# A change to a kernel

A Trainium2 kernel in raw Bass. Each change is traced through the code before it is run; then its result is given, and at the end why.

## The kernel

This version passes the check below. Parts that the changes do not touch are left out, as marked.

~~~python
import numpy as np
import concourse.bass as bass
from concourse import mybir
from concourse.alu_op_type import AluOpType as ALU
F32 = mybir.dt.float32
BF16 = mybir.dt.bfloat16
F16 = mybir.dt.float16
FP8 = mybir.dt.float8e4
U8 = mybir.dt.uint8
ACT = mybir.ActivationFunctionType
AX = mybir.AxisListType
P = 128
B, SEQ, C = 2, 512, 128
TILES = B * SEQ // P
TPB = SEQ // P
KEYS, KPAD = 154, 160
KREM = KPAD - P
CTX = 96
NE = 16
LN_EPS = 1e-5
LOWEST = -1e30
MASKED_ROW = 1e29
HEADS = [16, 16, 4, 16]
DIM = [64, 64, 32, 8]
UNITS = [h // 4 for h in HEADS]
UNIT0 = [TILES * sum(UNITS[:l]) for l in range(4)]
SCALE = [1.0 / float(np.sqrt(np.float32(d))) for d in DIM]
# ... lines 28 to 31 left out
    at = 0
    for name, n in items:
        table[name] = (at, n)
# ... lines 35 to 53 left out
def build(nc, x, w128, w96, rows, mask, cf32, cbf, out):
# ... lines 55 to 60 left out
    X = sb("X", [P, TILES, C])
# ... lines 62 to 68 left out
    tg = sb("tg", [P, 8])
    bo_tg = sb("bo_tg", [P, 4, C])
    half = sb("half", [P, 1])
    G = [sb(f"G{s}", [P, B, 16, KEYS]) for s in range(2)]
    VOM = [sb(f"VOM{s}", [P, B, 16, C]) for s in range(2)]
    VOR = [sb(f"VOR{s}", [P, B, 4, C]) for s in range(2)]
    WOM = sb("WOM", [P, 4 * C])
    V3S = sb("V3S", [P, B, 2, C])
    KT = sb("KT", [P, 2, B, KPAD])
    VT = sb("VT", [P, 3, B, KPAD])
# ... lines 79 to 82 left out
    xn = sb("xn", [P, 2, C])
    st6f = sb("st6f", [P, 2, 6])
    mvf = sb("mvf", [P, 2, 2])
    vef = sb("vef", [P, 2, 1])
    rstdf = sb("rstdf", [P, 2, 1])
    xf = sb("xf", [P, 2, C])
    xT = sb("xT", [P, 2, C])
    qT = sb("qT", [P, 2, C])
# ... lines 91 to 104 left out
    YT = sb("YT", [P, B, 1 + SEQ])
# ... lines 106 to 122 left out
    psum = nc.alloc_psum_tensor("psum", [P, 8, 512], F32)
    bank = [psum[:, i, :] for i in range(8)]
    def w(name, n=None, off=0):
        at, size = W128[name]
        at += GROUP_SHIFT[max(i for i in range(4) if at >= GROUP_AT[i])]
        return w128_sb[:, at + off:at + off + (size if n is None else n)]
    def wc(name, n=None, off=0):
        at, size = W96[name]
        return w96_sb[0:CTX, at + off:at + off + (size if n is None else n)]
    at = W96["wk0"][0]
    ys, PC, PCT, ge = (w96_sb[:, at + i * 2 * SEQ:at + (i + 1) * 2 * SEQ].rearrange("p (s n) -> p s n", s=2) for i in range(4))
    def row(name):
        at, size = ROWS[name]
        return rows_sb[:, at:at + size]
    ident = cf_sb[:, 0:P]
# ... lines 138 to 160 left out
    S = {n: sem(n) for n in names}
    def ln_index(l, t, second=False):
        return [0, 8, 24, 32][l] + (2 * t + second if l == 1 else t)
# ... lines 164 to 167 left out
    def pool_ln(pool, n):
        pool.wait_ge(S["mvs"], n + 1)
        pool.tensor_scalar(ve[:, n % 2, :], mv[:, n % 2, 1:2], LN_EPS, 1.0, ALU.add, ALU.mult).then_inc(S["ves"], 1)
        pool.wait_ge(S["ves"], n + 1)
        pool.tensor_tensor(rstd[:, n % 2, :], ve[:, n % 2, :], half[:, :], ALU.pow).then_inc(S["rstds"], 1)
    def dve_ln_apply(dve, n, src, dst):
        dve.wait_ge(S["rstds"], n + 1)
        dve.tensor_scalar(dst, src, mv[:, n % 2, 0:1], rstd[:, n % 2, :], ALU.subtract, ALU.mult).then_inc(S["lnout"], 1)
    def dve_f_stats(dve, l, t):
        n = TILES * l + t
        if l == 0:
            dve.wait_ge(S["xupd"], 2 + t + 1)
        else:
            dve.wait_ge(S["xupd"], XUPD[l] + t + 3)
        dve.bn_stats(st6f[:, n % 2, :], X[:, t, :]).then_inc(S["fstats"], 1)
        dve.wait_ge(S["fstats"], n + 1)
        dve.bn_aggr(mvf[:, n % 2, :], st6f[:, n % 2, :]).then_inc(S["fmvs"], 1)
    def pool_f_ln(pool, l, t):
        n = TILES * l + t
        pool.wait_ge(S["fmvs"], n + 1)
        pool.tensor_scalar(vef[:, n % 2, :], mvf[:, n % 2, 1:2], LN_EPS, 1.0, ALU.add, ALU.mult).then_inc(S["fves"], 1)
        pool.wait_ge(S["fves"], n + 1)
        pool.tensor_tensor(rstdf[:, n % 2, :], vef[:, n % 2, :], half[:, :], ALU.pow).then_inc(S["frstds"], 1)
# ... lines 191 to 198 left out
        dve.tensor_scalar(xf[:, n % 2, :], X[:, t, :], mvf[:, n % 2, 0:1], rstdf[:, n % 2, :], ALU.subtract, ALU.mult).then_inc(S["flnout"], 1)
    bank6_read = [(S["vom_sb"], 16)]
    def bank6(pe, sem_name, count):
        pe.wait_ge(*bank6_read[0])
        bank6_read[0] = (S[sem_name], count)
# ... lines 204 to 315 left out
    def dve_pre16(dve):
# ... lines 317 to 322 left out
        for n in range(2 * HEAD2):
# ... lines 324 to 327 left out
            for j in range(2):
                last = dve.tensor_copy(VOM[l][:, :, 2 * blk + j, :], bank[4 + 2 * j][:, 0:B * C].rearrange("p (b c) -> p b c", b=B))
# ... lines 330 to 335 left out
    def pe_pre1_kv(pe, l):
# ... lines 337 to 350 left out
        for b in range(B):
            for j in range(4):
                mm = pe.matmul(bank[3][32 * j:32 * j + 32, (2 * b + 1) * C:(2 * b + 2) * C], wc("ctx", KREM, b * KPAD + P), wc("wv3"),
                               start=True, stop=True)
        mm.then_inc(S["kv_psum"], 1)
    def pe_pre1_unit(pe, l, k):
# ... lines 357 to 365 left out
        for j in range(4):
            mm = pe.matmul(bank[3][32 * j:32 * j + 32, 0:C], VT[:, n % 2, b, P:KPAD], WOM[:, j * C:(j + 1) * C], start=True, stop=True)
        mm.then_inc(S["vo_psum"], 1)
    def act_pre1_kv(act, l):
        n = KV0[l]
        act.wait_ge(S["kv_psum"], n + 1)
        bias = w("bk3") if l == 3 else 0.0
        act.activation(KT[:, n % 2, :, :], bank[2][:, 0:B * KPAD].rearrange("p (b k) -> p b k", b=B), ACT.Identity,
                       bias=bias).then_inc(S["kt_sb"], 1)
# ... lines 375 to 390 left out
    def pool_pre1_g2(pool):
        n = KV0[2]
        pool.wait_ge(S["kt_sb"], n + 1)
        for b in range(B):
            last = pool.tensor_tensor(G[0][:, b, 0:4, :], KT[:, n % 2, b, 0:KEYS].unsqueeze(1).to_broadcast([P, 4, KEYS]),
                                      hm2.unsqueeze(2).to_broadcast([P, 4, KEYS]), ALU.mult)
        last.then_inc(S["g_sb"], 1)
    K3 = [G[1][:, b, 0:8, :] for b in range(B)]
# ... lines 399 to 401 left out
    def pool_pre1_3(pool):
# ... lines 403 to 409 left out
        for b in range(B):
            last = pool.tensor_tensor(V3[b], V3S[:, b, 0, :].rearrange("p (r d) -> p r d", r=4).unsqueeze(2).to_broadcast([P, 4, 4, 32]),
# ... lines 412 to 414 left out
        for b in range(B):
            pool.tensor_tensor(K3R[b].rearrange("p (j k) -> p j k", j=4)[:, :, 0:KEYS - P],
                               K3[b][:, 0:4, P:KEYS], K3[b][:, 4:8, P:KEYS], ALU.add)
            last = pool.tensor_tensor(V3R[b], V3S[:, b, 1, :].rearrange("p (r d) -> p r d", r=4),
# ... lines 419 to 426 left out
    def pe_scores(pe, l, t, g):
# ... lines 428 to 437 left out
        for i in range(2):
            dst = sview(u)[i][:, 0:2 * KEYS]
            h = 4 * g + 2 * i
            mm = pe.matmul(dst, lhs, G[l % 2][:, t // TPB, h:h + 2, :], start=True, stop=(l != 1))
            if l == 1:
                mm = pe.matmul(dst, identb, maskb[:, t % TPB, :].unsqueeze(1).to_broadcast([P, 2, KEYS]),
                               start=False, stop=True)
        mm.then_inc(S["scores"], 1)
    def dve_max(dve, l, t, g):
# ... lines 447 to 449 left out
        last = dve.tensor_reduce((nmr if l == 1 else nm)[:, u % 2, :].rearrange("p (i h) -> p i h", i=2),
                                 psum[:, 2 * (u % 2):2 * (u % 2) + 2, 0:2 * KEYS].rearrange("p i (h k) -> p i h k", h=2), AX.X, ALU.max, negate=True)
        if l == 1:
            last.then_inc(S["rawmax"], 1)
            dve.wait_ge(S["rawmax"], u - UNIT0[1] + 1)
            last = dve.tensor_scalar(nm[:, u % 2, :], nmr[:, u % 2, :], MASKED_ROW, None, ALU.min)
        last.then_inc(S["negmax"], 1)
    def act_exp(act, l, t, g, half):
# ... lines 458 to 462 left out
        for j in (2 * half, 2 * half + 1):
            a = act.activation(E[:, u % 2, j, 0:KEYS], sview(u)[j // 2][:, (j % 2) * KEYS:(j % 2 + 1) * KEYS], ACT.Exp,
                               bias=nm[:, u % 2, j:j + 1], accum_out=rs[:, u % 2, j:j + 1])
# ... lines 466 to 505 left out
    def pool_xbias(pool, l, t):
        n = ln_index(l, t)
        pool.wait_ge(S["lnout"], n + 1)
        if l == 0 and t == 0:
            pool.wait_ge(S["botg_ready"], 4)
        pool.tensor_tensor(X[:, t, :], X[:, t, :], bo_tg[:, l, :], ALU.add).then_inc(S["xbias"], 1)
# ... lines 512 to 523 left out
    def dve_a_stats(dve, l, t):
        if xready(l, t):
            dve.wait_ge(S["f0_upd"] if l == 1 else S["xupd"], xready(l, t))
        elif t == 0:
            dve.wait_ge(in_x, 16)
        dve_ln_stats(dve, ln_index(l, t), X[:, t, :])
    def dve_a_apply(dve, l, t):
        n = ln_index(l, t)
        a = TILES * l + t
        dve.wait_ge(S["xt_psum"], a + 1)
        dve_ln_apply(dve, n, X[:, t, :], xn[:, t % 2, :])
        if l == 1:
            dve.wait_ge(S["lnout"], n + 1)
            dve_ln_stats(dve, n + 1, xn[:, t % 2, :])
# ... lines 538 to 593 left out
    bq_s = sb("bq_s", [P, 1])
    table = sb("table", [P, 1])
    def prepare(eng, kind, layers, i):
        per = UNITS[layers[0]]
        for p in ([i % 4] if per == 4 else (3, 2, 1, 0)):
            at, tile = divmod(i // 4 + 1 if per == 4 else i + 5 - p, TILES)
            if 0 <= at < len(layers):
                l = layers[at]
                if kind == "dve":
                    (dve_a_stats, dve_a_apply, dve_a_apply2, nothing)[p](eng, l, tile)
                if kind == "pool" and p == 0:
                    pool_a(eng, l, tile)
                if l == 2 and p == 3 and tile >= 2:
                    continue
                if kind == "pe":
                    ((nothing, nothing, nothing, pe_xT) if l == 1 else (nothing, nothing, pe_xT, pe_q))[p](eng, l, tile)
                if kind == "act":
                    ((nothing, nothing, nothing, act_xT) if l == 1 else (nothing, nothing, act_xT, act_q))[p](eng, l, tile)
# ... lines 612 to 658 left out
        at = GATE[(l, b)]
# ... lines 660 to 751 left out
    def pe_y(pe, l, t):
        k = TILES * (l - 1) + t
        pe.wait_ge(S["flnout"], TILES * l + t + 1)
        bank6(pe, "y_sb", k + 1)
        pe.transpose(bank[6][:, 0:P], xf[:, t % 2, :], ident).then_inc(S["y_psum"], 1)
    def act_y(act, l, t):
        k = TILES * (l - 1) + t
        b, i = divmod(t, TPB)
        act.wait_ge(S["y_psum"], k + 1)
        act.activation(YT[:, b, 1 + i * P:1 + (i + 1) * P], bank[6][:, 0:P], ACT.Copy).then_inc(S["y_sb"], 1)
        if l == 1:
            if k >= 1:
                act.wait_ge(S["sq"], k)
            act.activation(ub[:, 0, :], xf[:, t % 2, :], ACT.Square, accum_out=ss[:, b, i, :]).then_inc(S["sq"], 1)
# ... lines 766 to 768 left out
    def pe_logits(pe, l, b):
# ... lines 770 to 775 left out
        for i in range(TPB):
            mm = pe.matmul(bank[6][:, i * NE:(i + 1) * NE], YT[:, b, 1 + i * P:1 + (i + 1) * P], weights, start=True, stop=True)
        mm.then_inc(S["lg_psum"], 1)
    GATE_READ = [1, 14, 28, 34]
    def dve_split(dve, m):
# ... lines 781 to 786 left out
        dve.tensor_tensor(left[:, :, :], src, parts[0], ALU.subtract).then_inc(S["t3_step"], 1)
# ... lines 788 to 790 left out
        dve.tensor_tensor(parts[2], left[:, :, :], parts[1], ALU.subtract).then_inc(S["rw_ready"], 1)
    rwT_psum = bank[6][0:96, 0:SEQ // 2].bitcast(BF16)
    def pe_rwT(pe, m):
        pe.wait_ge(S["rw_ready"], m + 1)
        bank6(pe, "rwt_sb", m + 1)
        for i in range(TPB):
            mm = pe.transpose(rwT_psum[:, i * P:(i + 1) * P], RW3[:, m % 2, i, :], identb)
        mm.then_inc(S["rwt_psum"], 1)
    T3_READ = [0, 0, 2 * NE + 8, 2 * NE + 16]
    def act_rwT(act, m):
# ... lines 801 to 803 left out
        act.activation(T3[:, m % 2, :], rwT_psum, ACT.Copy).then_inc(S["rwt_sb"], 1)
# ... lines 805 to 810 left out
    def gate_links(dve, at):
        step = [at]
        def link(ins):
            step[0] += 1
            ins.then_inc(S["gate"], 1)
            dve.wait_ge(S["gate"], step[0])
        return link
    def dve_gate1a(dve, b, part):
        link = gate_links(dve, 13 * b + (0, 3, 6)[part])
        lg, _, rp, fb, hard = (gt[i][:, :, :] for i in range(5))
# ... lines 821 to 828 left out
        if part == 1:
            for i in range(TPB):
                last = dve.max(m8[:, i, :], gt[0][:, i, :])
            link(last)
            link(dve.tensor_copy(mr[:, :, 0:2], m8[:, :, 0:2]))
            for i in range(TPB):
                last = dve.match_replace(gt[2][:, i, :], mr[:, i, :], gt[0][:, i, :], -3e38)
# ... lines 836 to 842 left out
    def dve_gate1b(dve, b):
# ... lines 844 to 848 left out
        dve.reciprocal(col[2][:, :, :], col[1][:, :, :]).then_inc(S["cr"], 1)
# ... lines 850 to 852 left out
    def act_gate1(act, b):
        act.wait_ge(S["gate"], 13 * b + 3)
        act.activation(gt[1][:, :, :], gt[6][:, :, :], ACT.Exp).then_inc(S["gate_act"], 1)
# ... lines 856 to 880 left out
    weighted = [ys[:, 0, :], ys[:, 1, :], ge[:, 0, :], ge[:, 1, :]]
    def pe_f1_qkv(pe, b):
# ... lines 883 to 885 left out
        for e in range(NE):
# ... lines 887 to 898 left out
            if e % 2:
                if b and e == 1:
                    pe.wait_ge(S["vt1_sb"], b)
                for i in range(2):
                    mm = pe.matmul(bank[5][64 * i:64 * i + 64, :], w("v", 64, 64 * (e - 1 + i)), weighted[(r - 1 + i) % 4],
                                   start=(e == 1), stop=(e == NE - 1))
                mm.then_inc(S["qkv_psum"], 1)
# ... lines 906 to 909 left out
    def dve_f1_qkv(dve, b):
        if b == 0:
            dve.tensor_tensor(stack, ident[:, 0:64], ident[:, 64:128], ALU.add).then_inc(S["stack"], 1)
        for e in range(NE):
# ... lines 914 to 917 left out
            dve.tensor_tensor(weighted[r % 4], YT[:, b, 1:], rbank(r)[:, :], ALU.mult).then_inc(S["ys_ready"], 1)
# ... lines 919 to 928 left out
    def act_f1_qkv(act, b):
# ... lines 930 to 938 left out
        act.activation(q1[:, :], bank[4][0:64, :], ACT.Copy, scale=0.125).then_inc(S["q1_sb"], 1)
        act.activation(vT, bank[5][:, :], ACT.Copy).then_inc(S["vt1_sb"], 1)
    def pe_f1_slot(pe, b, s):
        if s == 0:
# ... lines 943 to 946 left out
            for i in range(TPB):
                mm = pe.matmul(bank[1][:, 64 * i:64 * i + 64], vT[:, i * P:(i + 1) * P], stack, start=True, stop=True)
            mm.then_inc(S["v_psum"], 1)
        if 0 <= s - 3 < TPB:
            pe_f1_turn(pe, b, s - 3)
        if 0 <= s - 2 < TPB:
# ... lines 953 to 957 left out
            for j in range(i + 1):
                mm = pe.matmul(bank[7][:, 0:64], PCT[:, k % 2, j * P:(j + 1) * P], v1[:, j, :], start=(j == 0), stop=(j == i))
            mm.then_inc(S["ca_psum"], 1)
        if 0 <= s - 1 < TPB:
# ... lines 962 to 968 left out
            for j in range(i + 1):
                mm = pe.transpose(bank[1][:, j * P:(j + 1) * P], PC[:, k % 2, j * P:(j + 1) * P], ident)
            mm.then_inc(S["ct_psum"], 1)
# ... lines 972 to 979 left out
    def pe_f1_turn(pe, b, i):
        k = TPB * b + i
        pe.wait_ge(S["adup_ready"], k + 1)
        bank6(pe, "at_sb", k + 1)
        pe.transpose(bank[6][:, 0:P], adup[:, :, :], ident).then_inc(S["at_psum"], 1)
    def dve_f1_slot(dve, b, s):
# ... lines 986 to 990 left out
        if 0 <= s - 2 < TPB:
# ... lines 992 to 994 left out
            dve.reciprocal(col[2][:, i, :], col[1][:, i, :]).then_inc(S["cr"], 1)
# ... lines 996 to 1001 left out
        if s < TPB:
            k = TPB * b + s
            dve.wait_ge(S["cs"], k + 1)
            dve.tensor_reduce(col[3][:, s, :], bank[0][:, 0:(s + 1) * P], AX.X, ALU.max, negate=True).then_inc(S["cmax"], 1)
    def act_f1_slot(act, b, s):
        if 0 <= s - 3 < TPB:
            i = s - 3
            act.wait_ge(S["at_psum"], TPB * b + i + 1)
            act.activation(aT[b][:, i * P:(i + 1) * P], bank[6][:, 0:P], ACT.Copy).then_inc(S["at_sb"], 1)
        if 0 <= s - 1 < TPB:
# ... lines 1012 to 1016 left out
            act.activation(PCT[:, k % 2, 0:(i + 1) * P], bank[1][:, 0:(i + 1) * P], ACT.Copy).then_inc(S["ct_sb"], 1)
        if s < TPB:
# ... lines 1019 to 1022 left out
            act.activation(PC[:, k % 2, 0:(s + 1) * P], bank[0][:, 0:(s + 1) * P], ACT.Exp, bias=col[3][:, s, :],
# ... lines 1024 to 1053 left out
    def pe_f1_out(pe, o):
        b, e = divmod(o, 8)
# ... lines 1056 to 1064 left out
        for i in range(TPB):
            mm = pe.matmul(bank[5 - b][:, i * C:(i + 1) * C], ys[:, o % 2, i * P:(i + 1) * P], w("o", 128, 128 * e),
                           start=(e == 0 and i == 0), stop=(e == 7), skip_group_check=True)
        mm.then_inc(S["o_psum"], 1)
    def dve_f1_out(dve, o):
        b, e = divmod(o, 8)
# ... lines 1071 to 1078 left out
        dve.tensor_tensor(ys[:, o % 2, :], aT[b], rbank(r)[:, :], ALU.mult).then_inc(S["ys_ready"], 1)
# ... lines 1080 to 1082 left out
    def dve_xupd_batch(dve, b, gate, src=5):
        dve.scalar_tensor_tensor(X[:, TPB * b:TPB * (b + 1), :], bank[src][:, :].rearrange("p (t c) -> p t c", t=TPB),
                                 tg[:, gate:gate + 1], X[:, TPB * b:TPB * (b + 1), :], ALU.mult, ALU.add).then_inc(S["xupd"], 1)
    def dve_gate2a(dve, b):
# ... lines 1087 to 1090 left out
        link(dve.tensor_reduce(col[0][:, :, 0], lgp, AX.X, ALU.max))
        link(dve.tensor_tensor(gt[0][:, :, :], lgp, col[0][:, :, :].to_broadcast([P, TPB, NE]), ALU.subtract))
    def dve_gate2b(dve, b, part):
        m = 2 + b
        link = gate_links(dve, 26 + 6 * b + (2, 4)[part])
        if part == 0:
            dve.wait_ge(S["gate_act"], m + 1)
            link(dve.tensor_reduce(col[1][:, :, 0], gt[1][:, :, :], AX.X, ALU.add))
            dve.reciprocal(col[2][:, :, :], col[1][:, :, :]).then_inc(S["cr"], 1)
            dve.wait_ge(S["cr"], 10 + b + 1)
            link(dve.tensor_tensor(gt[2][:, :, :], gt[1][:, :, :], col[2][:, :, :].to_broadcast([P, TPB, NE]), ALU.mult))
        if part == 1:
            for i in range(TPB):
                last = dve.max(m8[:, i, :], gt[2][:, i, :])
            link(last)
            link(dve.tensor_copy(mr[:, :, 0:4], m8[:, :, 0:4]))
            for i in range(TPB):
                last = dve.match_replace(gt[3][:, i, :], mr[:, i, :], gt[2][:, i, :], 0.0)
            last.then_inc(S["cnorm"], 1)
            dve.wait_ge(S["cnorm"], b + 1)
            dve.tensor_tensor(RW[b][:, :, :], gt[2][:, :, :], gt[3][:, :, :], ALU.subtract).then_inc(S["rw"], 1)
            dve_split(dve, m)
    def act_gate2(act, b):
        act.wait_ge(S["gate"], 26 + 6 * b + 2)
        act.activation(gt[1][:, :, :], gt[0][:, :, :], ACT.Exp).then_inc(S["gate_act"], 1)
    R2 = OUT1 + 16
    NUP = 9
    def a2_tail(eng, kind):
        if kind == "pe":
            pe_y(eng, 2, 3)
# ... lines 1121 to 1123 left out
            pe_y(eng, 2, 4)
            pe_pv(eng, 2, 7, 0)
        if kind == "act":
            act_y(eng, 2, 3)
            act_pt(eng, 2, 7, 0)
            act_gate2(eng, 0)
            act_y(eng, 2, 4)
            eng.activation(table[:, :], half[:, :], ACT.Gelu)
        if kind == "dve":
            dve_xupd(eng, 2, 5)
            dve_f_stats(eng, 2, 5)
# ... lines 1135 to 1139 left out
            dve_f_stats(eng, 2, 6)
            dve_f_apply(eng, 2, 5)
            dve_xupd(eng, 2, 7)
            dve_f_stats(eng, 2, 7)
            dve_f_apply(eng, 2, 6)
        if kind == "pool":
            for t in (5, 6, 7):
                pool_f_ln(eng, 2, t)
    def f2_side(eng, kind, n):
        if n < 3:
            if kind == "pe":
                pe_y(eng, 2, 5 + n)
            if kind == "act":
                act_y(eng, 2, 5 + n)
# ... lines 1154 to 1169 left out
        first3(eng, kind, *divmod(n, NUP))
    NF2 = B * NUP
    up_bank = [bank[0], bank[1], bank[4]]
    up_out = [ge[:, 0, :], ge[:, 1, :], PCT[:, 0, :]]
# ... lines 1174 to 1178 left out
    def pe_f2(pe):
        def up(n):
            b, k = divmod(n, NUP)
            if n >= 3:
                pe.wait_ge(S["gelu_ready"], n - 2)
            if k == 0:
                pe.wait_ge(S["y_sb"], TILES + TPB * (b + 1))
            pe.matmul(up_bank[n % 3][:, :], w("up", 128, 128 * k), YT[:, b, 1:], start=True, stop=True).then_inc(S["up_psum"], 1)
        def down(n):
            b, k = divmod(n, NUP)
            if k == 0:
                pe.wait_ge(S["gelu_ready"], n + 1)
                if b:
                    pe.wait_ge(S["xupd"], XDONE["a2"])
                src = up_out[n % 3]
            else:
                pe.wait_ge(S["ys_ready"], r2(n) + 1)
                src = ys[:, q2(n) % 2, :]
            for i in range(TPB):
                mm = pe.matmul(down_bank[b][:, i * C:(i + 1) * C], src[:, i * P:(i + 1) * P], w("down", 128, 128 * k),
                               start=(k == 0 and i == 0), stop=(k == NUP - 1), skip_group_check=True)
            mm.then_inc(S["o_psum"], 1)
# ... lines 1201 to 1203 left out
        for n in range(NF2):
            if n + 2 < NF2:
                up(n + 2)
            b, k = divmod(n + 1, NUP)
# ... lines 1208 to 1227 left out
    def dve_f2(dve):
        def weigh(n):
# ... lines 1230 to 1234 left out
            dve.tensor_tensor(ys[:, q2(n) % 2, :], up_out[n % 3], rbank(r2(n))[:, :], ALU.mult).then_inc(S["ys_ready"], 1)
# ... lines 1236 to 1242 left out
    nm3 = sb("nm3", [P, 2, 16])
    P3 = VOM[0][:, :, :, :].rearrange("p b h c -> p b (h c)")
    P3R = VOR[0][:, :, :, :].rearrange("p b h c -> p b (h c)")
    nhl = [NR[:, i, :, :].rearrange("p h k -> p (h k)").bitcast(BF16)[:, 0:P] for i in range(2)]
# ... lines 1247 to 1289 stand in the diff
            pe.wait_ge(S["xupd"], BASE3)
        else:
            pe.wait_ge(S["ex3"], 3 * t)
        for j in range(4):
            for r in range(4):
                pe.matmul(bank[2 + r][:, j * P:(j + 1) * P], K3[t // TPB][row4[r], 4 * (r % 2) + j, 0:P], qT[row4[r], t % 2, :], start=True, stop=False)
            for r in range(4):
                mm = pe.matmul(bank[2 + r][:, j * P:(j + 1) * P], selm[row4[r], j * P:(j + 1) * P], mT[t % 2][row4[r], :], start=False, stop=True)
        mm.then_inc(S["st_psum"], 1)
    def pe_sr(pe, t):
        pe.wait_ge(S["ex3"], 3 * t + 2)
        for r in range(4):
            pe.matmul(bank[2 + r][:, 0:P], K3R[t // TPB][row4[r], :], qT[row4[r], t % 2, :], start=True, stop=False)
        for r in range(4):
            mm = pe.matmul(bank[2 + r][:, 0:P], selm[row4[r], 4 * P:5 * P], mT[t % 2][row4[r], :], start=False, stop=True)
        mm.then_inc(S["sr_psum"], 1)
    def act_st(act, t):
        act.wait_ge(S["st_psum"], t + 1)
        if t >= 2:
            act.wait_ge(S["pv3"], 2 * t - 2)
        for i in range(2):
            act.activation(P3[:, t % 2, 8 * i * P:8 * (i + 1) * P], psum[:, 2 + 2 * i:4 + 2 * i, :].rearrange("p b q -> p (b q)"),
                           ACT.Exp).then_inc(S["ex3"], 1)
# ... lines 1313 to 1321 stand in the diff
        for j in range(4):
            for r in range(4):
                lhs = V3[b][:, r, j, :] if part == 0 else colmask[:, 32 * j:32 * j + 32]
                pe.matmul(o[row4[r], :], lhs, P3[:, t % 2, (4 * r + j) * P:(4 * r + j + 1) * P], start=(j == 0), stop=False)
# ... lines 1326 to 1350 stand in the diff
        pool.wait_ge(S["y_sb"], 2 * TILES + t + 1)
        if t >= 2:
            pool.wait_ge(S["f3_rk"], t - 1)
        before, now = YT[:, b, i * P:(i + 1) * P], YT[:, b, 1 + i * P:1 + (i + 1) * P]
        step, part = PC[:, t % 2, 0:C], PC[:, t % 2, C:3 * C].rearrange("p (m q) -> p m q", m=2)
        pool.tensor_tensor(step, now, before, ALU.subtract).then_inc(S["f3_a"], 1)
        pool.wait_ge(S["f3_a"], 2 * t + 1)
        pool.tensor_tensor(part, step.unsqueeze(1).to_broadcast([P, 2, C]), mu2.unsqueeze(2).to_broadcast([P, 2, C]), ALU.mult).then_inc(S["f3_a"], 1)
# ... lines 1359 to 1458 stand in the diff
            def load(i):
                at, to, shift = GROUP_AT[i], GROUP_AT[i + 1], GROUP_SHIFT[i]
                sp.dma_start(w128_sb[:, at + shift:to + shift], w128[:, at:to]).then_inc(in_w[i], 16)
            def load96(i, *spans):
# ... lines 1463 to 1476 left out
            sp.dma_start(X[:, :, :], x.rearrange("b (t p) c -> p (b t) c", p=P)).then_inc(in_x, 16)
# ... lines 1478 to 1483 left out
            for upto in (TPB, TILES - 1, TILES):
                sp.wait_ge(S["f3_upd"], upto)
                sp.dma_start(out.rearrange("b (t p) c -> p (b t) c", p=P)[:, done:upto, :], X[:, done:upto, :]).then_inc(out_done, 16)
# ... lines 1487 to 1489 left out
        def _(pool):
            pool.memset(half[:, :], -0.5)
# ... lines 1492 to 1494 left out
            pool.memset(YT[:, :, 0:1], 0.0)
# ... lines 1496 to 1500 left out
            pool_pre1_3(pool)
            for o in range(8, 16):
                first2(pool, "pool", o)
            attention([2], pool, "pool", -1, 1)
# ... lines 1505 to 1511 stand in the diff
            act.dma_start(cf_sb[:, :], cf32).then_inc(in_c, 16)
            act.dma_start(mask_u8[:, :, :], mask.rearrange("(t p) k -> p t k", p=P)).then_inc(in_mask, 16)
            act.sem_inc(S["exps"], 2)
# ... lines 1515 to 1518 left out
            for b in range(B):
                act_f1_qkv(act, b)
            f1_second(act, "act")
# ... lines 1522 to 1528 stand in the diff
            dve.sem_inc(S["xupd"], 2)
            dve_pre16(dve)
            dve.wait_ge(S["setup_pool"], 1)
            attention([0, 1], dve, "dve", -2, 4)
            for b in range(B):
                dve_f1_qkv(dve, b)
                if b == 0:
                    dve.wait_ge(in_w[3], 16)
                    dve.tensor_scalar(bq_s[:, :], w("bq3"), SCALE[3], None, ALU.mult)
            f1_second(dve, "dve")
            dve.memset(mr[:, :, :], -1.0)
# ... lines 1540 to 1546 stand in the diff
            pe.sem_inc(S["pv"], 2)
            pe.sem_inc(S["xt_psum"], 2)
            pe_pre16(pe)
            pe.wait_ge(in_c, 32)
            attention([0, 1], pe, "pe", -4, 4)
            for b in range(B):
                pe_f1_qkv(pe, b)
            f1_second(pe, "pe")
# ... lines 1555 to 1561 stand in the diff
    up = np.concatenate([f("L2_ffn_shared_up"), f("L2_ffn_routed_up")]).reshape(18 * 64, C)
    down = np.concatenate([f("L2_ffn_shared_down"), f("L2_ffn_routed_down")]).transpose(0, 2, 1).reshape(18 * 64, C)
    colv = lambda k: f(k).reshape(P, 1)
    parts = {
# ... lines 1566 to 1573 left out
        "wq3": f("L3_xattn_w_q"), "wo3": f("L3_xattn_w_o"),
# ... lines 1575 to 1578 left out
        "wr": f("L3_ffn_W_r").T, "wk": f("L3_ffn_W_k").T, "wv": f("L3_ffn_W_v").T,
# ... lines 1580 to 1582 left out
    ctx[:, :KEYS] = f("ctx_768")
# ... lines 1584 to 1592 left out
def constants():
# ... lines 1594 to 1597 left out
    cf[:, 2 * P:2 * P + 32] = (r[:, None] // 32 == r[None, :32] // 8) & (r[:, None] % 32 < KEYS - P)
# ... lines 1599 to 1605 left out
    at = 2 * P + NE * P
# ... lines 1607 to 1612 left out
    cb[:, at + 4 * P:at + 5 * P] = (head == 4 * (r[:, None] // 32) + r[None, :] // 32) & (r[None, :] % 32 < KEYS - P)
# ... lines 1614 to 1625 left out
~~~

## The check

Each version is built for the chip and then run in the instruction-level simulator with its race detector on. The run must end, and the outputs must be finite and agree with the reference within bounds. A version can fail by a data race, a semaphore race, a deadlock, NaN or inf, wrong values, a read of memory that it has not written, or a refusal by the build. The simulator fills memory that was never written with NaN and refuses most reads of bytes that still belong to an earlier tile. The race detector takes semaphore waits and drains, with what follows from them, as order. Queue order serves between TensorE's matmuls and transposes, except in the row-tile case below; on another engine it does not order a compute instruction's write after an earlier compute instruction's read, whatever the distance. It also counts as data races, when nothing orders them, two engines on one PSUM bank and 32-partition quadrant, reads included; two matmuls from different row tiles of one tiling mode into one bank and quadrant; and two Pool instructions in which different Q7 cores both read or both write the same 16 partitions, the cores being counted from each operand's start partition. A wait on an engine's compute instruction covers its earlier compute instructions. Most reads of SBUF or PSUM bytes last written under another tensor's name are refused, padding included.

## Change 1, to the kernel above

~~~diff
--- before.py
+++ after.py
@@ -1247,43 +1247,83 @@
     mT = [NR[:, i, :, :].rearrange("p h k -> p (h k)").bitcast(BF16)[:, P:2 * P] for i in range(2)]
     oT = [PT[:, i, 0, :] for i in range(2)]
     rden = [PT[:, i, 1, :] for i in range(2)]
-    mT_psum = bank[6][:, 0:64].bitcast(BF16)
     row4 = [slice(32 * r, 32 * r + 32) for r in range(4)]
     BASE3 = 2 + XUPD[3]
+    HEADS3 = [slice(0, 3), slice(3, 6), slice(6, 8)]
     def pe_s3(pe, t, g):
         if g == 0:
             pe.wait_ge(S["q_sb"], TILES + t + 1)
         if t == 0 and g == 0:
             pe.wait_ge(S["g_sb"], KV0[4])
-        if 4 * t + g:
-            pe.wait_ge(S["max3"], 4 * t + g)
+        if 3 * t + g:
+            pe.wait_ge(S["max3"], 3 * t + g)
+        if g == 0 and t >= 5:
+            pe.wait_ge(S["f3_u"], t - 4)
+        n = HEADS3[g].stop - HEADS3[g].start
         for i in range(2):
             r = slice(64 * i, 64 * i + 64)
-            mm = pe.matmul(bank[i][:, 0:2 * KEYS], qT[r, t % 2, :], K3[t // TPB][r, 2 * g:2 * g + 2, :], start=True, stop=True)
+            mm = pe.matmul(bank[i][:, 0:n * KEYS], qT[r, t % 2, :], K3[t // TPB][r, HEADS3[g], :], start=True, stop=True)
         mm.then_inc(S["s3"], 1)
     def dve_max3(dve, t, g):
-        dve.wait_ge(S["s3"], 4 * t + g + 1)
-        dst = nm3[:, t % 2, :].rearrange("p (i h) -> p i h", i=2)[:, :, 2 * g:2 * g + 2]
-        dve.tensor_reduce(dst, psum[:, 0:2, 0:2 * KEYS].rearrange("p i (h k) -> p i h k", h=2), AX.X, ALU.max,
+        dve.wait_ge(S["s3"], 3 * t + g + 1)
+        n = HEADS3[g].stop - HEADS3[g].start
+        dst = nm3[:, t % 2, :].rearrange("p (i h) -> p i h", i=2)[:, :, HEADS3[g]]
+        dve.tensor_reduce(dst, psum[:, 0:2, 0:n * KEYS].rearrange("p i (h k) -> p i h k", h=n), AX.X, ALU.max,
                           negate=True).then_inc(S["max3"], 1)
     def dve_nhl(dve, t):
         both = nhl[t % 2].rearrange("p (r s h) -> p r s h", r=4, s=2)
         src = nm3[:, t % 2, :].unsqueeze(1).to_broadcast([P, 4, 16])
-        dve.wait_ge(S["max3"], 4 * t + 4)
+        dve.wait_ge(S["max3"], 3 * t + 3)
         if t >= 2:
             dve.wait_ge(S["mt_psum"], t - 1)
         dve.tensor_copy(both[:, :, 0, :], src).then_inc(S["nh3"], 1)
         dve.wait_ge(S["nh3"], t + 1)
         dve.tensor_tensor(both[:, :, 1, :], src, both[:, :, 0, :], ALU.subtract).then_inc(S["nhl3"], 1)
+    y3_psum, mT_psum = bank[6][:, 0:P], bank[6][:, P:P + 64].bitcast(BF16)
+    rk3_psum, xT3_psum = bank[6][:, 0:2 * P], bank[6][:, 2 * P:3 * P]
+    fv3_psum, q3_psum, wo3_at = bank[0][:, 0:P], bank[6][:, 0:P], bank[7][:, 2 * P:3 * P]
+    def tiles(*ts):
+        return [0 <= t < TILES for t in ts]
+    def end1(i):
+        return (S["mt_psum"], i) if i - 1 < TILES else (S["y_psum"], 2 * TILES + i - 3)
+    def end2(i):
+        return (S["xt_psum"], 2 + 3 * TILES + i + 2) if i + 1 < TILES else (S["f3_rk"], i - 3)
+    def pe_free1(pe, i):
+        pe.wait_ge(S["q_sb"], TILES + min(i + 1, TILES))
+    def pe_free2(pe, i):
+        if i == 0:
+            pe.wait_ge(S["q_sb"], TILES + 1)
+        if 1 <= i <= TILES:
+            pe.wait_ge(S["mt_sb"], i)
+        if i >= 4:
+            pe.wait_ge(S["y_sb"], 2 * TILES + i - 3)
+    def pe_free3(pe, i):
+        if i >= 4:
+            pe.wait_ge(S["f3_relu"], i - 3)
     def pe_mt(pe, t):
         pe.wait_ge(S["nhl3"], t + 1)
-        bank6(pe, "mt_sb", t + 1)
         pe.transpose(mT_psum, nhl[t % 2], identb).then_inc(S["mt_psum"], 1)
     def act_mt(act, t):
         act.wait_ge(S["mt_psum"], t + 1)
         if t >= 2:
             act.wait_ge(S["sr_psum"], t - 1)
         act.activation(mT[t % 2], mT_psum, ACT.Copy).then_inc(S["mt_sb"], 1)
+    def pe_xT3(pe, t):
+        pe.wait_ge(S["lnout"], ln_index(3, t) + 1)
+        pe.transpose(xT3_psum, xn[:, t % 2, :], ident).then_inc(S["xt_psum"], 1)
+    def act_xT3(act, t):
+        act.wait_ge(S["xt_psum"], 3 * TILES + t + 3)
+        if t >= 2:
+            act.wait_ge(S["q_psum"], TILES + t - 1)
+        act.activation(xT[:, t % 2, :], xT3_psum, ACT.Copy).then_inc(S["xt_sb"], 1)
+    def pe_q3(pe, t):
+        pe.wait_ge(S["xt_sb"], 3 * TILES + t + 1)
+        pe.matmul(q3_psum, w("wq3"), xT[:, t % 2, :], start=True, stop=True).then_inc(S["q_psum"], 1)
+    def act_q3(act, t):
+        act.wait_ge(S["q_psum"], TILES + t + 1)
+        if t >= 2:
+            act.wait_ge(S["sr_psum"], t - 1)
+        act.activation(qT[:, t % 2, :], q3_psum, ACT.Identity, bias=bq_s[:, :], scale=SCALE[3]).then_inc(S["q_sb"], 1)
     def pe_st(pe, t):
         pe.wait_ge(S["mt_sb"], t + 1)
         if t == 0:
@@ -1313,9 +1353,15 @@
     def act_sr(act, t):
         act.wait_ge(S["sr_psum"], t + 1)
         act.activation(P3R[:, t % 2, :].rearrange("p (r q) -> p r q", r=4), psum[:, 2:6, 0:P], ACT.Exp).then_inc(S["ex3"], 1)
+    LAST = TILES - 1
     def pe_pv3(pe, t, part):
-        if part == 0:
+        if part == 1:
             pe.wait_ge(S["ex3"], 3 * t + 3)
+            if t == 0:
+                pe.wait_ge(S["xupd"], BASE3)
+            else:
+                pe.wait_ge(S["o3"], t)
+        else:
             pe.wait_ge(S["xupd"], BASE3 + t)
         o = bank[7][:, part * C:(part + 1) * C]
         b = t // TPB
@@ -1326,25 +1372,44 @@
         for r in range(4):
             mm = pe.matmul(o[row4[r], :], V3R[b][:, r, :] if part == 0 else remmask, P3R[:, t % 2, r * P:(r + 1) * P], start=False, stop=True)
         mm.then_inc(S["pv3"], 1)
+    def dve_rden(dve, t):
+        dve.wait_ge(S["pv3"], 2 * t + 1)
+        dve.reciprocal(rden[t % 2], bank[7][:, C:2 * C]).then_inc(S["rc3"], 1)
     def dve_o3(dve, t):
         dve.wait_ge(S["pv3"], 2 * t + 2)
-        dve.reciprocal(rden[t % 2], bank[7][:, C:2 * C]).then_inc(S["rc3"], 1)
         dve.wait_ge(S["rc3"], t + 1)
         if t >= 2:
             dve.wait_ge(S["wo3_psum"], t - 1)
         dve.tensor_tensor(oT[t % 2], bank[7][:, 0:C], rden[t % 2], ALU.mult).then_inc(S["o3"], 1)
     def pe_wo3(pe, t):
         pe.wait_ge(S["o3"], t + 1)
-        pe.matmul(bank[7][:, 2 * C:3 * C], oT[t % 2], w("wo3"), start=True, stop=True).then_inc(S["wo3_psum"], 1)
+        if t < LAST:
+            pe.wait_ge(S["rc3"], t + 2)
+        pe.matmul(bank[5][:, 0:P] if t == LAST else wo3_at, oT[t % 2], w("wo3"), start=True, stop=True).then_inc(S["wo3_psum"], 1)
     def dve_xupd3(dve, t):
         dve.wait_ge(S["wo3_psum"], t + 1)
         dve.wait_ge(S["xbias"], 3 * TILES + t + 1)
-        dve.scalar_tensor_tensor(X[:, t, :], bank[7][:, 2 * C:3 * C], tg[:, 3:4], X[:, t, :], ALU.mult, ALU.add).then_inc(S["xupd"], 1)
+        dve.scalar_tensor_tensor(X[:, t, :], bank[5][:, 0:P] if t == LAST else wo3_at, tg[:, 3:4], X[:, t, :], ALU.mult, ALU.add).then_inc(S["xupd"], 1)
     def pool_f3_apply(pool, t):
         n = 3 * TILES + t
         pool.wait_ge(S["frstds"], n + 1)
         pool.wait_ge(S["y_psum"], 2 * TILES + t - 1)
         pool.tensor_scalar(xf[:, n % 2, :], X[:, t, :], mvf[:, n % 2, 0:1], rstdf[:, n % 2, :], ALU.subtract, ALU.mult).then_inc(S["flnout"], 1)
+    def dve_f3_apply(dve, t):
+        n = 3 * TILES + t
+        dve.wait_ge(S["frstds"], n + 1)
+        dve.wait_ge(S["y_psum"], 2 * TILES + t - 1)
+        dve.tensor_scalar(xf[:, n % 2, :], X[:, t, :], mvf[:, n % 2, 0:1], rstdf[:, n % 2, :], ALU.subtract, ALU.mult).then_inc(S["flnout"], 1)
+    def pe_y3(pe, t):
+        pe.wait_ge(S["flnout"], 3 * TILES + t + 1)
+        pe.transpose(bank[2][:, 0:P] if t == LAST else y3_psum, xf[:, t % 2, :], ident).then_inc(S["y_psum"], 1)
+    def act_y3(act, t):
+        b, i = divmod(t, TPB)
+        if t >= LAST - 1:
+            act.wait_ge(S["y_psum"], 2 * TILES + t + 1)
+        else:
+            act.wait_ge(*end1(t + 4))
+        act.activation(YT[:, b, 1 + i * P:1 + (i + 1) * P], bank[2][:, 0:P] if t == LAST else y3_psum, ACT.Copy).then_inc(S["y_sb"], 1)
     mu2 = w128_sb[:, W128["muR"][0] + GROUP_SHIFT[3]:W128["muR"][0] + GROUP_SHIFT[3] + 2]
     def pool_f3_mix(pool, t):
         b, i = divmod(t, TPB)
@@ -1359,100 +1424,195 @@
         pool.wait_ge(S["f3_a"], 2 * t + 2)
         pool.tensor_tensor(ys[:, t % 2, 0:2 * C].rearrange("p (m q) -> p m q", m=2), part, before.unsqueeze(1).to_broadcast([P, 2, C]),
                            ALU.add).then_inc(S["f3_b"], 1)
+    def dve_f3_mix(dve, t):
+        b, i = divmod(t, TPB)
+        dve.wait_ge(S["y_sb"], 2 * TILES + t + 1)
+        dve.wait_ge(S["f3_rk"], t - 1)
+        before, now = YT[:, b, i * P:(i + 1) * P], YT[:, b, 1 + i * P:1 + (i + 1) * P]
+        dve.tensor_tensor(PC[:, t % 2, 0:C], now, before, ALU.subtract).then_inc(S["f3_a"], 1)
+        dve.wait_ge(S["f3_a"], 2 * t + 1)
+        for m in range(2):
+            last = dve.scalar_tensor_tensor(ys[:, t % 2, m * C:(m + 1) * C], PC[:, t % 2, 0:C], mu2[:, m:m + 1], before, ALU.mult, ALU.add)
+        last.then_inc(S["f3_b"], 1)
+    def rk_psum(t):
+        return bank[3][:, 0:2 * P] if t == LAST else rk3_psum
     def pe_f3_rk(pe, t):
         pe.wait_ge(S["f3_b"], t + 1)
-        bank6(pe, "f3_relu", t + 1)
-        pe.matmul(bank[6][:, 0:C], w("wk"), ys[:, t % 2, C:2 * C], start=True, stop=True)
-        pe.matmul(bank[6][:, C:2 * C], ys[:, t % 2, 0:C], w("wr"), start=True, stop=True).then_inc(S["f3_rk"], 1)
+        pe.matmul(rk_psum(t)[:, 0:C], w("wk"), ys[:, t % 2, C:2 * C], start=True, stop=True)
+        pe.matmul(rk_psum(t)[:, C:2 * C], ys[:, t % 2, 0:C], w("wr"), start=True, stop=True).then_inc(S["f3_rk"], 1)
     def act_f3(act, t):
-        act.wait_ge(S["f3_rk"], t + 1)
+        if t >= LAST - 1:
+            act.wait_ge(S["f3_rk"], t + 1)
+        else:
+            act.wait_ge(*end2(t + 4))
         if t >= 2:
             act.wait_ge(S["f3_v"], t - 1)
             act.wait_ge(S["f3_u"], t - 1)
-        act.activation(ge[:, t % 2, 0:C], bank[6][:, 0:C], ACT.Relu).then_inc(S["f3_r"], 1)
-        act.activation(PCT[:, t % 2, 0:C], bank[6][:, C:2 * C], ACT.Tanh, scale=0.5).then_inc(S["f3_relu"], 1)
+        act.activation(ge[:, t % 2, 0:C], rk_psum(t)[:, 0:C], ACT.Relu).then_inc(S["f3_r"], 1)
+        act.activation(PCT[:, t % 2, 0:C], rk_psum(t)[:, C:2 * C], ACT.Tanh, scale=0.5).then_inc(S["f3_relu"], 1)
+    def act_f3_square(act, t):
         act.wait_ge(S["f3_r"], t + 1)
         act.activation(ge[:, t % 2, C:2 * C], ge[:, t % 2, 0:C], ACT.Square).then_inc(S["f3_k2"], 1)
     def pe_f3_v(pe, t):
         pe.wait_ge(S["f3_k2"], t + 1)
-        bank6(pe, "f3_u", t + 1)
-        pe.matmul(bank[6][:, 0:C], ge[:, t % 2, C:2 * C], w("wv"), start=True, stop=True).then_inc(S["f3_v"], 1)
+        pe.wait_ge(S["max3"], 3 * min(t + 5, TILES))
+        if t >= 1:
+            pe.wait_ge(S["f3_u"], t)
+        pe.matmul(bank[4][:, 0:P] if t == LAST else fv3_psum, ge[:, t % 2, C:2 * C], w("wv"), start=True, stop=True).then_inc(S["f3_v"], 1)
     def dve_f3_out(dve, t):
         dve.wait_ge(S["f3_v"], t + 1)
-        dve.scalar_tensor_tensor(PCT[:, t % 2, C:2 * C], PCT[:, t % 2, 0:C], 1.0, bank[6][:, 0:C], ALU.add, ALU.mult).then_inc(S["f3_u"], 1)
+        dve.scalar_tensor_tensor(PCT[:, t % 2, C:2 * C], PCT[:, t % 2, 0:C], 1.0, bank[4][:, 0:P] if t == LAST else fv3_psum, ALU.add, ALU.mult).then_inc(S["f3_u"], 1)
         dve.wait_ge(S["f3_u"], t + 1)
         dve.scalar_tensor_tensor(X[:, t, :], PCT[:, t % 2, C:2 * C], tgh[:, :], X[:, t, :], ALU.mult, ALU.add).then_inc(S["f3_upd"], 1)
     def pe_warm(pe, dst, n):
         for i in range(n):
             pe.matmul(dst, identb, cb_sb[:, 0:512], start=True, stop=True)
-    NHL, TURN, REST, PV, DEN, OUT, WO, UPD, FSTAT, FY, FRK, FV, FOUT = 4, 5, 7, 8, 10, 10, 11, 11, 12, 14, 16, 17, 18
-    def attention3(eng, kind):
-        for i in range(4 * (TILES - 1) + FOUT + 1):
-            t, g = divmod(i, 4)
-            def at(step):
-                n, r = divmod(i - step, 4)
-                return n if r == 0 and 0 <= n < TILES else None
-            if kind == "pe":
-                if t < TILES:
-                    pe_s3(eng, t, g)
-                prepare(eng, kind, [3], i)
-                if at(NHL) is not None:
-                    pe_mt(eng, at(NHL))
-                if i < TURN:
-                    pe_warm(eng, bank[4], 3)
-                if at(REST) is not None:
-                    pe_sr(eng, at(REST))
-                if at(TURN) is not None:
-                    pe_st(eng, at(TURN))
-                if at(PV) is not None:
-                    pe_pv3(eng, at(PV), 0)
-                if at(DEN) is not None:
-                    pe_pv3(eng, at(DEN), 1)
-                if at(FY) is not None:
-                    pe_y(eng, 3, at(FY))
-                if at(FRK) is not None:
-                    pe_f3_rk(eng, at(FRK))
-                if at(FV) is not None:
-                    pe_f3_v(eng, at(FV))
-                if at(WO) is not None:
-                    pe_wo3(eng, at(WO))
-                if i > 4 * TILES:
-                    pe_warm(eng, bank[0], 2)
-            if kind == "act":
-                if i == 0:
-                    eng.activation(table[:, :], half[:, :], ACT.Exp)
-                prepare(eng, kind, [3], i)
-                if at(NHL) is not None:
-                    act_mt(eng, at(NHL))
-                if at(REST) is not None:
-                    act_sr(eng, at(REST))
-                if at(TURN) is not None:
-                    act_st(eng, at(TURN))
-                if at(FY) is not None:
-                    act_y(eng, 3, at(FY))
-                if at(FRK) is not None:
-                    act_f3(eng, at(FRK))
-            if kind == "dve":
-                if at(NHL) is not None:
-                    dve_nhl(eng, at(NHL))
-                if at(FSTAT) is not None:
-                    dve_f_stats(eng, 3, at(FSTAT))
-                prepare(eng, kind, [3], i)
-                if at(FOUT) is not None:
-                    dve_f3_out(eng, at(FOUT))
-                if t < TILES:
-                    dve_max3(eng, t, g)
-                if at(OUT) is not None:
-                    dve_o3(eng, at(OUT))
-                if at(UPD) is not None:
-                    dve_xupd3(eng, at(UPD))
-            if kind == "pool":
-                if at(FSTAT) is not None:
-                    pool_f_ln(eng, 3, at(FSTAT))
-                    pool_f3_apply(eng, at(FSTAT))
-                if at(FY) is not None:
-                    pool_f3_mix(eng, at(FY))
-                prepare(eng, kind, [3], i)
+    def pe_attention3(pe):
+        for i in range(TILES + 1):
+            s3, st, pv, wo, y = tiles(i, i - 1, i - 2, i - 3, i - 4)
+            after = i + 1 < TILES
+            if s3:
+                pe_s3(pe, i, 0)
+            if i == 0:
+                pe_warm(pe, bank[4], 4)
+            pe_free1(pe, i)
+            if y:
+                pe_y3(pe, i - 4)
+            if st:
+                pe_mt(pe, i - 1)
+            if pv:
+                pe_pv3(pe, i - 2, 1)
+            if s3:
+                pe_s3(pe, i, 1)
+            if i == 0:
+                pe_warm(pe, bank[4], 4)
+            pe_free2(pe, i)
+            if y:
+                pe_f3_rk(pe, i - 4)
+            if after:
+                pe_xT3(pe, i + 1)
+            if wo:
+                pe_wo3(pe, i - 3)
+            if st:
+                pe_st(pe, i - 1)
+            if s3:
+                pe_s3(pe, i, 2)
+            if i == 0:
+                pe_warm(pe, bank[4], 4)
+            if pv:
+                pe_pv3(pe, i - 2, 0)
+            pe_free3(pe, i)
+            if y:
+                pe_f3_v(pe, i - 4)
+            if after:
+                pe_q3(pe, i + 1)
+            if st:
+                pe_sr(pe, i - 1)
+        i = TILES + 1
+        pe_free1(pe, i)
+        pe_y3(pe, 5)
+        pe_warm(pe, bank[1], 2)
+        pe_pv3(pe, 7, 1)
+        pe_free2(pe, i)
+        pe_f3_rk(pe, 5)
+        pe_wo3(pe, 6)
+        pe_pv3(pe, 7, 0)
+        pe_f3_v(pe, 5)
+        pe_warm(pe, bank[1], 2)
+        pe_free3(pe, i)
+        pe_y3(pe, 6)
+        pe_wo3(pe, 7)
+        pe_warm(pe, bank[1], 5)
+        pe_free2(pe, i + 1)
+        pe_f3_rk(pe, 6)
+        pe_warm(pe, bank[1], 2)
+        pe_y3(pe, 7)
+        pe_warm(pe, bank[1], 2)
+        pe_f3_v(pe, 6)
+        pe_warm(pe, bank[1], 2)
+        pe_f3_rk(pe, 7)
+        pe_warm(pe, bank[1], 2)
+        pe_f3_v(pe, 7)
+    def act_attention3(act):
+        act.activation(table[:, :], half[:, :], ACT.Exp)
+        for i in range(TILES + 2):
+            _, st, _, _, y = tiles(i, i - 1, i - 2, i - 3, i - 4)
+            after = i + 1 < TILES
+            if y:
+                act_y3(act, i - 4)
+            if st:
+                act_mt(act, i - 1)
+            if y:
+                act_f3(act, i - 4)
+            if after:
+                act_xT3(act, i + 1)
+            if y:
+                act_f3_square(act, i - 4)
+            if st:
+                act_st(act, i - 1)
+            if after:
+                act_q3(act, i + 1)
+            if st:
+                act_sr(act, i - 1)
+        act_y3(act, 6)
+        act_f3(act, 6)
+        act_f3_square(act, 6)
+        act_y3(act, 7)
+        act_f3(act, 7)
+        act_f3_square(act, 7)
+    def dve_attention3(dve):
+        dve_a_stats(dve, 3, 1)
+        for i in range(TILES + 1):
+            s3, _, pv, wo, y = tiles(i, i - 1, i - 2, i - 3, i - 4)
+            if s3:
+                dve_max3(dve, i, 0)
+            if i + 1 < TILES:
+                dve_a_apply(dve, 3, i + 1)
+            if pv:
+                dve_rden(dve, i - 2)
+            if s3:
+                dve_max3(dve, i, 1)
+            if wo:
+                dve_xupd3(dve, i - 3)
+                dve_f_stats(dve, 3, i - 3)
+            if i + 2 < TILES:
+                dve_a_stats(dve, 3, i + 2)
+            if s3:
+                dve_max3(dve, i, 2)
+                dve_nhl(dve, i)
+            if pv:
+                dve_o3(dve, i - 2)
+            if y:
+                dve_f3_out(dve, i - 4)
+        dve_rden(dve, 7)
+        dve_xupd3(dve, 6)
+        dve_f_stats(dve, 3, 6)
+        dve_o3(dve, 7)
+        dve_f3_apply(dve, 6)
+        dve_f3_out(dve, 5)
+        dve_xupd3(dve, 7)
+        dve_f_stats(dve, 3, 7)
+        dve_f3_apply(dve, 7)
+        dve_f3_mix(dve, 7)
+        dve_f3_out(dve, 6)
+        dve_f3_out(dve, 7)
+    def pool_attention3(pool):
+        pool_ln(pool, ln_index(3, 1))
+        for i in range(TILES + 1):
+            _, _, _, wo, y = tiles(i, i - 1, i - 2, i - 3, i - 4)
+            if i + 1 < TILES:
+                pool_xbias(pool, 3, i + 1)
+            if y:
+                pool_f3_mix(pool, i - 4)
+            if wo:
+                pool_f_ln(pool, 3, i - 3)
+                pool_f3_apply(pool, i - 3)
+            if i + 2 < TILES:
+                pool_ln(pool, ln_index(3, i + 2))
+        pool_f3_mix(pool, 5)
+        pool_f_ln(pool, 3, 6)
+        pool_f3_mix(pool, 6)
+        pool_f_ln(pool, 3, 7)
     with nc.Block() as block:
         @block.sync
         def _(sp):
@@ -1505,7 +1665,7 @@
             a2_tail(pool, "pool")
             for n in range(NF2):
                 f2_side(pool, "pool", n)
-            attention3(pool, "pool")
+            pool_attention3(pool)
         @block.scalar
         def _(act):
             act.dma_start(rows_sb[:, :], rows.to_broadcast([P, NROWS])).then_inc(in_rows, 16)
@@ -1522,7 +1682,7 @@
             attention([2], act, "act", -1, 1)
             a2_tail(act, "act")
             act_f2(act)
-            attention3(act, "act")
+            act_attention3(act)
         @block.vector
         def _(dve):
             dve.memset(warm[:, :], 0.0).then_inc(S["warm_ready"], 1)
@@ -1540,7 +1700,7 @@
             attention([2], dve, "dve", -1, 1)
             a2_tail(dve, "dve")
             dve_f2(dve)
-            attention3(dve, "dve")
+            dve_attention3(dve)
         @block.tensor
         def _(pe):
             pe.sem_inc(S["pt_psum"], 2)
@@ -1555,7 +1715,7 @@
             attention([2], pe, "pe", -1, 1)
             a2_tail(pe, "pe")
             pe_f2(pe)
-            attention3(pe, "pe")
+            pe_attention3(pe)
 def layout(i):
     f = lambda k: np.asarray(i[k])
     w64 = lambda a: a.reshape(8, 128, a.shape[1]).transpose(1, 0, 2).reshape(128, -1)
~~~

### Trace

1. Hunks in order.
- Scores go from four groups of two heads to three groups (3, 3, 2): banks 0/1, `max3` at 3 per tile.
- New guards `pe_free1/2/3`, `end1/2`. Bank 6 now holds y, mT, rk, xT and q; f3_v moves to bank 0.
- New `pe_xT3`, `act_xT3`, `pe_q3`, `act_q3`.
- PV part 1 (denominator) now precedes part 0. `dve_rden` is split out. The last tile's wo3 uses bank 5.
- `dve_f3_apply`, `pe_y3`, `act_y3`, `dve_f3_mix`. Tile 7 uses banks 2, 3, 4.
- `attention3` is replaced by four hand-ordered schedules; the call sites follow.

2. Score shapes. 3*154 = 462 fp32, inside a 512-column bank. Heads 0:3, 3:6, 6:8 cover all eight in K3 and nm3. The last count per tile is 3t+3, which `dve_nhl` awaits. Does `max3(t,0)` overwrite nm3 while `nhl(t-2)` reads? It waits on s3(t,0), issued after `pe_mt(t-2)`, which awaited nhl3. Closed.

3. Bank 6, trip i=5. `pe_free1` waits q_sb >= 14, which is act_q3(5). PE then writes y3(1) and mt(4). `act_y3(1)` waits `end1(5)` = mt_psum >= 5, so ACT reads only after both writes. `pe_free2` waits mt_sb >= 5 and y_sb >= 18 before rk(1) and xT3(6). `act_f3(1)` waits `end2(5)` = xt_psum >= 33, and xT3(6) makes 2+24+7 = 33. q3(6) waits f3_relu >= 2 and xt_sb >= 31, after both ACT reads. Next trip, free1 wants 15, which act_q3(6) gives. No overlap.

4. Bank 6 at the edges. i=0: xT3(1) has q_sb >= 9 in front, an ACT event of tile 0. The f2 lines naming the last bank 6 readers are left out; printed users (y, logits, rwT) feed f2 work that PE itself consumes. i=7: `end2(7)` gives f3_rk >= 4; i=8: f3_rk >= 5 and mt_psum >= 8. i=9: `end1` gives y_psum >= 22, y3(5) exactly. Tail: y3(6) follows f3_relu >= 6, rk(6) follows y_sb >= 23, and tile 7 is elsewhere. Closed.

5. Bank 0. f3_v(t) waits max3 >= 3*min(t+5,8): at i=5, 18, which is max3(5,2). s3(6,0) waits f3_u >= 2, f3_out(1). f3_v(5) waits f3_u >= 5, f3_v(6) waits 6. Warm matmuls in bank 1 come after max3 >= 24 at i=8. Closed.

6. Bank 7, where DVE reads two regions while PE writes a third. At i=5: pv3(3,1) waits o3 >= 3, covering o3(2) and the earlier xupd3(1). wo3(2) waits rc3 >= 4, so rden(3) has read. pv3(3,0) waits xupd >= BASE3+3, so xupd3(2) has read. pv3(4,1) waits o3 >= 4.

7. First trip: at i=2 there is no wo3, hence no rc3 wait. Can pv3(0,0) write bank 7 while `dve_rden(0)` reads it? Its own wait is only xupd >= BASE3. Between them PE issues s3(2,1), waiting max3 >= 7 (max3(2,0), before rden: no help), then s3(2,2), waiting max3 >= 8, which is max3(2,1). DVE order is max3(2,0), apply, rden(0), max3(2,1). The check says a wait on an engine's compute instruction covers its earlier compute instructions, so `pe.wait_ge(S["max3"], 3 * t + g)` orders the read. Closed by that line.

8. Reordered accumulation: the Trainium skill's PSUM page says a starting matmul clears written-bits of its bank and quadrants, not data. Part 1, wo3 and part 0 are each complete before the next starts, so cleared bits harm nothing.

9. Banks 2 to 5. st(t) waits ex3 >= 3t, sr waits 3t+2. pv3(7,1) waits ex3 >= 24, so ACT is finished before wo3(7) in 5, y3(7) in 2, rk(7) in 3, v(7) in 4. DVE takes 5 and 4, ACT 2 and 3.

10. SBUF reuse. xT: act_xT3(t) waits q_psum >= 8+t-1, q3(t-2). qT and mT: sr_psum >= t-1. P3: pv3 >= 2t-2, both parts of t-2. rden[t%2]: rden(t) waits pv3, and pv3(t,1) waited o3 >= t. oT: wo3_psum. xn: xt_psum >= 25+t, transposes through t-2.

11. mvf: does f_stats(t) overwrite what Pool's apply(t-2) reads? xupd3(t) before it waits wo3(t), issued at i=t+3 after y3(t-1), and y3(t-2) had awaited that flnout. st6f follows by the same chain. PCT C:2C, written again by f3_out(t): f3_v(t) waits a max3 issued after f3_out(t-2); in the tail rc3 >= 8 and flnout of tile 7 serve. Closed.

12. Shared counters. f3_a: Pool adds 14 over tiles 0..6, DVE one, then waits 15. Could the DVE increment come before Pool's fourteenth? DVE waits y_sb >= 24; y3(7) follows rk(6), which waited f3_b >= 7, and Pool raises that after its f3_a steps. Ordered; f3_b likewise. flnout: DVE's first increment follows frstds >= 31, issued by Pool after apply(5). Ordered.

13. `dve_f3_mix` operands: PC, YT, ys and mu2 are SBUF on 128 partitions, mu2 a [P,1] scalar with one value per partition; w128 feeds fp32 matmuls. The RAW on PC has `f3_a` >= 15. The last readers of slot 1 of ys and PC are tile 5's, covered by f3_rk >= 6. Arithmetic equals Pool's (delta*mu + before).

14. Deadlock, steady trip. PE s3(i,0) needs DVE i-1. y3(i-4) needs Pool apply of trip i-1. xT3(i+1) needs DVE apply(i+1), whose rstd Pool made in trip i-1. wo3 needs rden(i-2), fed by pv3 part 1 earlier. f3_v needs max3(i,2), whose predecessor xupd3(i-3) needs the already issued wo3. act_q3(i+1) waits sr(i-1), which needs act_st(i-1), earlier on ACT. No cycle.

15. Deadlock, tail. DVE: rden(7), xupd3(6), o3(7), apply(6), out(5), xupd3(7), apply(7), mix(7), out(6), out(7). PE: pv3(7,1), rk(5), wo3(6), pv3(7,0), v(5), y3(6), wo3(7), rk(6), y3(7), v(6), rk(7), v(7). Each DVE wait meets an earlier PE item. Pool: mix(5), f_ln(6), mix(6), f_ln(7); mix(6) needs act_y3(6), which needs DVE apply(6), then f_ln(7) serves apply(7). Each tile runs once per stage: ACT's loop to i=9 plus 6 and 7, DVE outs 0..4, 5, 6, 7.

16. Weighing. No fault was found. The riskiest access is pv3(0,0) in bank 7 against rden(0), closed by s3(2,2)'s wait max3 >= 8. The remaining doubt is in left-out lines: bank 6 readers at the end of f2, and `pool_a`'s and `dve_ln_stats`'s bodies. The forecast is a pass.

Verdict before the run: it passes the check (chance of passing: 85 in 100).

### Result

The version passed the check. It also gave the right result on a Trainium2 chip.

## Why change 1 passed

A near version failed with a data race:

~~~text
PsumBankConflict: PSUM bank conflict (core 0): DVE READ(psum) and the earlier Activation READ(psum) both use PSUM bank 6, partitions 0-31, and nothing orders them: the earlier instruction is Activation instruction #586 and engine DVE is only synchronized with Activation instructions through #584.
Prior Instruction I-1670 : ACT Activation wait:S[sr_psum]>=1 out=[dt.bfloat16@NR_set+128:[[512, 128], [1, 128]]] in=[dt.bfloat16@psum_set+6656:[[8192, 128], [1, 128]], 0, 1, 0] func=ActivationFunctionType.Copy  update:S[mt_sb]++1
[cut]
~~~

From that version to this one (the hunks that bear on the fault; 3 others are left out):

~~~diff
--- before.py
+++ after.py
@@ -1258,4 +1258,6 @@
         if 3 * t + g:
             pe.wait_ge(S["max3"], 3 * t + g)
+        if g == 0 and t >= 5:
+            pe.wait_ge(S["f3_u"], t - 4)
         n = HEADS3[g].stop - HEADS3[g].start
         for i in range(2):
@@ -1278,30 +1280,21 @@
         dve.wait_ge(S["nh3"], t + 1)
         dve.tensor_tensor(both[:, :, 1, :], src, both[:, :, 0, :], ALU.subtract).then_inc(S["nhl3"], 1)
-    y3_psum, wo3_at, mT_psum = bank[6][:, 0:P], bank[6][:, P:2 * P], bank[6][:, 2 * P:2 * P + 64].bitcast(BF16)
+    y3_psum, mT_psum = bank[6][:, 0:P], bank[6][:, P:P + 64].bitcast(BF16)
     rk3_psum, xT3_psum = bank[6][:, 0:2 * P], bank[6][:, 2 * P:3 * P]
-    fv3_psum, q3_psum = bank[6][:, 0:P], bank[6][:, P:2 * P]
+    fv3_psum, q3_psum, wo3_at = bank[0][:, 0:P], bank[6][:, 0:P], bank[7][:, 2 * P:3 * P]
     def tiles(*ts):
         return [0 <= t < TILES for t in ts]
     def end1(i):
-        mt, wo, _ = tiles(i - 1, i - 3, i - 4)
-        return (S["mt_psum"], i) if mt else (S["wo3_psum"], i - 2) if wo else (S["y_psum"], 2 * TILES + i - 3)
+        return (S["mt_psum"], i) if i - 1 < TILES else (S["y_psum"], 2 * TILES + i - 3)
     def end2(i):
         return (S["xt_psum"], 2 + 3 * TILES + i + 2) if i + 1 < TILES else (S["f3_rk"], i - 3)
-    def end3(i):
-        return (S["q_psum"], TILES + i + 2) if i + 1 < TILES else (S["f3_v"], i - 3)
     def pe_free1(pe, i):
-        if i + 1 < TILES:
-            pe.wait_ge(S["q_sb"], TILES + i + 1)
-        if i >= 5:
-            pe.wait_ge(S["f3_u"], i - 4)
+        pe.wait_ge(S["q_sb"], TILES + min(i + 1, TILES))
     def pe_free2(pe, i):
-        mt, wo, y = tiles(i - 1, i - 3, i - 4)
         if i == 0:
             pe.wait_ge(S["q_sb"], TILES + 1)
-        if mt:
+        if 1 <= i <= TILES:
             pe.wait_ge(S["mt_sb"], i)
-        if wo:
-            pe.wait_ge(S["xupd"], BASE3 + i - 2)
-        if y:
+        if i >= 4:
             pe.wait_ge(S["y_sb"], 2 * TILES + i - 3)
     def pe_free3(pe, i):
@@ -1368,4 +1362,6 @@
             else:
                 pe.wait_ge(S["o3"], t)
+        else:
+            pe.wait_ge(S["xupd"], BASE3 + t)
         o = bank[7][:, part * C:(part + 1) * C]
         b = t // TPB
@@ -1386,13 +1382,11 @@
             dve.wait_ge(S["wo3_psum"], t - 1)
         dve.tensor_tensor(oT[t % 2], bank[7][:, 0:C], rden[t % 2], ALU.mult).then_inc(S["o3"], 1)
-    LAST = TILES - 1
     def pe_wo3(pe, t):
         pe.wait_ge(S["o3"], t + 1)
+        if t < LAST:
+            pe.wait_ge(S["rc3"], t + 2)
         pe.matmul(bank[5][:, 0:P] if t == LAST else wo3_at, oT[t % 2], w("wo3"), start=True, stop=True).then_inc(S["wo3_psum"], 1)
     def dve_xupd3(dve, t):
-        if t == LAST:
-            dve.wait_ge(S["wo3_psum"], t + 1)
-        else:
-            dve.wait_ge(*end1(t + 3))
+        dve.wait_ge(S["wo3_psum"], t + 1)
         dve.wait_ge(S["xbias"], 3 * TILES + t + 1)
         dve.scalar_tensor_tensor(X[:, t, :], bank[5][:, 0:P] if t == LAST else wo3_at, tg[:, 3:4], X[:, t, :], ALU.mult, ALU.add).then_inc(S["xupd"], 1)
@@ -1462,10 +1456,10 @@
     def pe_f3_v(pe, t):
         pe.wait_ge(S["f3_k2"], t + 1)
+        pe.wait_ge(S["max3"], 3 * min(t + 5, TILES))
+        if t >= 1:
+            pe.wait_ge(S["f3_u"], t)
         pe.matmul(bank[4][:, 0:P] if t == LAST else fv3_psum, ge[:, t % 2, C:2 * C], w("wv"), start=True, stop=True).then_inc(S["f3_v"], 1)
     def dve_f3_out(dve, t):
-        if t >= LAST - 1:
-            dve.wait_ge(S["f3_v"], t + 1)
-        else:
-            dve.wait_ge(*end3(t + 4))
+        dve.wait_ge(S["f3_v"], t + 1)
         dve.scalar_tensor_tensor(PCT[:, t % 2, C:2 * C], PCT[:, t % 2, 0:C], 1.0, bank[4][:, 0:P] if t == LAST else fv3_psum, ALU.add, ALU.mult).then_inc(S["f3_u"], 1)
         dve.wait_ge(S["f3_u"], t + 1)
@@ -1485,6 +1479,4 @@
             if y:
                 pe_y3(pe, i - 4)
-            if wo:
-                pe_wo3(pe, i - 3)
             if st:
                 pe_mt(pe, i - 1)
@@ -1500,4 +1492,6 @@
             if after:
                 pe_xT3(pe, i + 1)
+            if wo:
+                pe_wo3(pe, i - 3)
             if st:
                 pe_st(pe, i - 1)
@@ -1577,11 +1569,11 @@
             if i + 1 < TILES:
                 dve_a_apply(dve, 3, i + 1)
-            if wo:
-                dve_xupd3(dve, i - 3)
-                dve_f_stats(dve, 3, i - 3)
             if pv:
                 dve_rden(dve, i - 2)
             if s3:
                 dve_max3(dve, i, 1)
+            if wo:
+                dve_xupd3(dve, i - 3)
+                dve_f_stats(dve, 3, i - 3)
             if i + 2 < TILES:
                 dve_a_stats(dve, 3, i + 2)
~~~

The easiest place to break is the set of small results of several tiles that share PSUM banks. The rule comes from the check: two engines on one bank and quadrant conflict, reads included. The Trainium skill's PSUM page says the same of ScalarE and VectorE reads.

The near version kept `wo3_at` in bank 6. The message names an ACT copy waiting `S[sr_psum]>=1`, read at +6656. That is `act_mt` for tile 2, since `t - 1` is 1, and bank 6 starts at 6144 bf16 elements, so 512 more is column 256, its `2 * P`. The DVE partner is not printed; likely `dve_xupd3` of tile 0. It waited `end1(3)`, mt_psum >= 3, the count the copy waits on too: PE is ordered before both readers, the readers are not ordered.

Here `fv3_psum, q3_psum, wo3_at = bank[0][:, 0:P], bank[6][:, 0:P], bank[7][:, 2 * P:3 * P]` leaves only ACT reading bank 6 in this stage, and only DVE reading banks 0 and 7. What remains is PE writes against one reader. In bank 7, o3 >= t, rc3 >= t + 2 and xupd >= BASE3 + t hold them, and in the first trip, with no `wo3`, s3(2,2)'s wait max3 >= 8. In bank 0, `max3` and `f3_u` do.

The trace in hindsight. The forecast was right. Steps 3 to 7 decided it: they count PE writes of sample trips against the reader of banks 6, 0 and 7, and step 7 finds the first-trip case with no `wo3`, closed by max3 >= 8. One gap: no step says outright that bank 6 has ACT readers alone in this stage, which is what the near version broke; step 6 only calls bank 7 DVE's and step 9 splits banks 2 to 5. Step 4 rested partly on left-out f2 lines for the last readers of bank 6, and step 16 left `pool_a` and `dve_ln_stats` open. The pass settles these for the simulator; the right result on the chip is a separate run.

To carry over. When small PSUM results are packed into shared banks, list the reading engines of each bank first: a wait that puts the matmuls before both an ACT and a DVE reader does not order the two reads. Then count each matmul's wait against the last read of its bank, first trips included, where a later stage's wait is still missing.
